# A change to a kernel

A Trainium2 kernel in raw Bass for eight cores. Each change is traced through the code before it is run; then its result is given, and at the end why.

## The inputs

From the reference program:

~~~python
kernel_name = 'mk_recurrent_d1_jaxref_1024_4e6351'
~~~

The reference program's inputs, by name, type and shape, before any split over the cores:

~~~text
L0_attn_x: float32 [2, 8192, 1024]
L0_attn_Wq: float32 [1024, 1024]
L0_attn_bq: float32 [1024]
L0_attn_Wk: float32 [1024, 1024]
L0_attn_bk: float32 [1024]
L0_attn_Wv: float32 [1024, 1024]
L0_attn_bv: float32 [1024]
L0_attn_Wo: float32 [1024, 1024]
L0_attn_bo: float32 [1024]
L0_ffn_W_fc: float32 [4096, 1024]
L0_ffn_ln_w: float32 [4096]
L0_ffn_ln_b: float32 [4096]
L0_ffn_W_proj: float32 [1024, 4096]
~~~

## The kernel

This version passes the check below. Parts that the changes do not touch are left out, as marked.

~~~python
import numpy as np
from contextlib import ExitStack
import ml_dtypes
import concourse.bass as bass
import concourse.mybir as mybir
F32 = mybir.dt.float32
BF16 = mybir.dt.bfloat16
AF = mybir.ActivationFunctionType
ALU = mybir.AluOpType
AXX = mybir.AxisListType.X
D = 1024
HP = 8
FF = 4096
HCN = FF // 128
SEQ = 8192
NG = SEQ // 512
OWN = SEQ // 4
LN_EPS = 1e-5
ABS_EPS = 1e-6
def build():
    nc = bass.Bass("TRN2", target_bir_lowering=False)
    def inp(name, shape, dt=F32):
        return nc.dram_tensor(name, shape, dt, kind="ExternalInput").ap()
# ... lines 24 to 31 left out
    bo_r = inp("bo_r", [128, D])
# ... lines 33 to 40 left out
    y = nc.dram_tensor("y", [OWN, D], F32, kind="ExternalOutput").ap()
    K_dram = nc.dram_tensor("K_dram", [HP, 128, SEQ], BF16).ap()
    V_dram = nc.dram_tensor("V_dram", [HP, 128, 64 * 192], BF16).ap()
    xn_dram = nc.dram_tensor("xn_dram", [4, 128, 4096], BF16).ap()
    z_dram = nc.dram_tensor("z_dram", [HCN, 128, OWN], F32).ap()
    wp_dram = nc.dram_tensor("wp_dram", [HCN, 128, D], BF16).ap()
    es = ExitStack()
    def sb(name, shape, dt=F32):
        return es.enter_context(nc.sbuf_tensor(name, shape, dt))
    S = nc.alloc_semaphore
# ... lines 51 to 57 left out
    bvc = sb("bvc", [128, 8])
    lnwc = sb("lnwc", [128, HCN])
    lnbc = sb("lnbc", [128, HCN])
    uacc = sb("uacc", [16, 4])
    udiag = sb("udiag", [16, 16])
# ... lines 63 to 67 left out
    psS = [es.enter_context(nc.psum_tensor(f"psS{i}", [128, 1024], F32)) for i in range(2)]
    pb = [es.enter_context(nc.psum_tensor(f"pb{i}", [128, 512], F32)) for i in range(4)]
    esA = ExitStack()
    sbA = lambda name, shape, dt=F32: esA.enter_context(nc.sbuf_tensor(name, shape, dt))
# ... lines 72 to 91 left out
    rst = [sbA(f"rst{i}", [128, 4]) for i in range(2)]
    esA.close()
    esW = ExitStack()
    wfc = esW.enter_context(nc.sbuf_tensor("wfc", [128, HCN * D], BF16))
    acc1 = esW.enter_context(nc.sbuf_tensor("acc1", [128, D], F32))
    acc0 = esW.enter_context(nc.sbuf_tensor("acc0", [128, D], F32))
    esB = ExitStack()
    sbB = lambda name, shape, dt=F32: esB.enter_context(nc.sbuf_tensor(name, shape, dt))
    xn5 = sbB("xn5", [128, 4096], BF16)
    zst = [sbB(f"zst{i}", [128, 512]) for i in range(4)]
    wfb = [sbB(f"wfb{i}", [128, D]) for i in range(2)]
    ta = sbB("ta", [128, D], BF16)
    tb = sbB("tb", [128, D], BF16)
    wpo = [sbB(f"wpo{i}", [128, D], BF16) for i in range(2)]
    Ksb = sbB("Ksb", [128, SEQ], BF16)
    Vsb = sbB("Vsb", [128, 64 * 192], BF16)
    Pb = [sbB(f"Pb{i}", [128, 1024], BF16) for i in range(3)]
    rs = sbB("rs", [128, 512])
    cx = sbB("cx", [128, 512])
    esB.close()
    esD = ExitStack()
    sbD = lambda name, shape, dt=F32: esD.enter_context(nc.sbuf_tensor(name, shape, dt))
    zb = [sbD(f"zb{i}", [128, D]) for i in range(3)]
    wo_sb = sbD("wo_sb", [128, 8 * D], BF16)
    bob = sbD("bob", [128, D])
    hT = [sbD(f"hT{i}", [128, HCN * 256], BF16) for i in range(2)]
    t1 = [sbD(f"t1{i}", [128, 512]) for i in range(2)]
    hsq = [sbD(f"hsq{i}", [128, D], BF16) for i in range(2)]
    hs = sbD("hs", [128, D])
    hs1 = sbD("hs1", [128, 256])
    hq1 = sbD("hq1", [128, 512])
    xf = [sbD(f"xf{i}", [128, D]) for i in range(2)]
    out = [sbD(f"out{i}", [128, D]) for i in range(2)]
    meanc = sbD("meanc", [128, 16])
    negmu = sbD("negmu", [128, 16])
    varc = sbD("varc", [128, 16])
    rstdc = sbD("rstdc", [128, 16])
    esD.close()
    esW.close()
    esW2 = ExitStack()
    wpp = esW2.enter_context(nc.sbuf_tensor("wpp", [128, HCN * D], BF16))
    esW2.close()
    s_const = S("const_by_gpsimd")
    q_const = S("q_const")
    q_wk = [S(f"q_wk{i}") for i in range(4)]
    q_wv = S("q_wv")
    q_wq = S("q_wq")
# ... lines 139 to 163 left out
    s_gd = S("gamma_dve")
    s_gp = S("gamma_pe")
    s_bd = S("bound_dve")
    s_bp = S("bound_pe")
    s_ba = S("bound_act")
    q_kv = [S(f"q_kv{i}") for i in range(4)]
    s_S = S("scores")
    s_ex = S("exps")
    s_mask = S("masked")
    s_pv = S("pv")
    s_ue = S("unit_copied")
    s_nr = S("unit_norm_steps")
    q_wf = [S("q_wf0"), S("q_wf1")]
    s_tn = S("ternary_steps")
    s_tern = S("ternary_done")
    q_wp = [S("q_wp0"), S("q_wp1")]
    q_xt = S("q_xt")
    s_f = S("fc_done")
    s_zc = S("fc_copied")
    q_z = [S(f"q_z{i}") for i in range(4)]
    q_w2 = S("q_w2")
    q_wo = S("q_wo")
    q_bo = S("q_bo")
    q_zb = [S(f"q_zb{i}") for i in range(3)]
    s_gelu = S("gelu_done")
    s_hsq = S("h_squared")
    s_ha = S("h_added")
    s_hqa = S("h2_summed")
    s_hr = S("h_sums_folded")
# ... lines 193 to 204 left out
    KU = lambda g, p: 4 * g + 4 * (g // 4) + p
    QU = lambda s, p: 20 * s + 16 + p
    NU = 80
    NST = [16 * s + 16 for s in range(4)]
    UNITS = [(q, s) for q in range(8) for s in range(4)]
    G0 = [0]
    for q, s in UNITS:
        G0.append(G0[-1] + NST[s])
    NSTEP = G0[-1]
    STEPS = [(u, q, s, kc, max(0, kc // 4 - 4 * s)) for u, (q, s) in enumerate(UNITS) for kc in range(NST[s])]
    DIAG = [kc >= 16 * s for (u, q, s, kc, a) in STEPS]
    NDIAG = [0]
    for d in DIAG:
        NDIAG.append(NDIAG[-1] + d)
    FREE = [G for G in range(NSTEP) if not DIAG[G]]
    TILE_STEPS = [(j, i) for j in range(64) for i in range(3 if j < 32 else 6)]
    PREP = {(FREE[n] if n < 96 else FREE[96 + 3 * (n - 96)]): ji for n, ji in enumerate(TILE_STEPS)}
    FILL0, FILL1 = 64, 1184
    def slots(G):
        k = G - G0[STEPS[G][0]]
        return 0 if not FILL0 <= G < FILL1 else 10 if k == 2 else 1
    SLOTS = [slots(G) for G in range(NSTEP)]
    FILL = [8 * 4 * HCN * sum(SLOTS[:G]) // sum(SLOTS) for G in range(NSTEP + 1)]
    FDONE = [next(G for G in range(NSTEP) if FILL[G + 1] >= 8 * n + 8) for n in range(4 * HCN)]
    BLOCKS_AT = {G: [n for n in range(4 * HCN) if FDONE[n] == G] for G in set(FDONE)}
    FREE_AT = {G0[4 * q + 3] + 16 * r + 15: (q + 1, r) for q in range(7) for r in range(4)}
    tr_ps = [psS[0][:, 0:512].bitcast(BF16), psS[0][:, 512:1024].bitcast(BF16)]
    kA, kB = psS[1][:, 0:512], psS[1][:, 512:1024]
    v0, v1 = pb[0], pb[1]
    ku, qu = pb[2], pb[3]
    cA, cB = pb[0], pb[1]
    fps = [pb[2], pb[3]]
    cps = [psS[0][:, 0:512], psS[0][:, 512:1024]]
    stp, sqp = pb[0], pb[1][:, 0:512]
# ... lines 239 to 249 left out
        e.wait_ge(q_vo[0], 16 * 8)
        e.wait_ge(q_vo[1], 16 * 8)
        e.wait_ge(q_xn, 16 * 4)
    def attn_over(e):
        e.wait_ge(s_pv, NSTEP)
        e.wait_ge(s_nr, 12 * 32)
    def ffn1_over(e):
        e.wait_ge(s_f, 4 * HCN)
        e.wait_ge(s_zc, 4 * HCN)
        for i in range(4):
            e.wait_ge(q_z[i], 16 * HCN)
    def prep_over(e):
        e.wait_ge(s_tern, 64)
        e.wait_ge(q_wp[0], 16 * 16)
        e.wait_ge(q_wp[1], 16 * 16)
    def sync_program(e):
        def load_x(g, sub):
            if g:
                e.wait_ge(s_xn, 4 * (g - 1) + sub + 1)
            r0 = 512 * g + 128 * sub
            e.dma_start(out=xt[:, sub * D:(sub + 1) * D], in_=x_kv[r0:r0 + 128, :]).then_inc(q_x[sub], 16)
        def load_tab(t):
            s, r = divmod(t, 5)
            if t >= 2:
                e.wait_ge(s_rope, 4 * (t - 1))
            src = tabq[s] if r == 4 else tabk[4 * s + r]
            e.dma_start(out=tab[t % 2][:], in_=src).then_inc(q_tab[t % 2], 16)
        def store_k(g, p):
            n = 4 * g + p
            e.wait_ge(s_rope, KU(g, p) + 1)
            e.dma_start(out=K_dram.rearrange("(r f) p c -> f p r c", f=4)[p][:, :, g * 512:(g + 1) * 512],
                        in_=kr[n % 2][:].rearrange("p (r c) -> p r c", r=2)).then_inc(q_ko[n % 2], 16)
# ... lines 282 to 294 left out
        for g in range(NG):
# ... lines 296 to 309 left out
            e.dma_start(out=V_dram.rearrange("q p (c v) -> p q c v", v=192)[:, :, 4 * g:4 * g + 4, :],
                        in_=Vst[g % 2][:].rearrange("p (q c v) -> p q c v", q=8, c=4)).then_inc(q_vo[g % 2], 16)
            if g % 4 == 3 and t + 3 < 20:
                load_tab(t + 3)
        proj_over(e)
        def load_kv(q, r):
            e.dma_start(out=Ksb[:, 2048 * r:2048 * (r + 1)],
                        in_=K_dram[q, :, 2048 * r:2048 * (r + 1)]).then_inc(q_kv[r], 16)
            e.dma_start(out=Vsb[:, 16 * 192 * r:16 * 192 * (r + 1)],
                        in_=V_dram[q, :, 16 * 192 * r:16 * 192 * (r + 1)]).then_inc(q_kv[r], 16)
        for r in range(4):
            load_kv(0, r)
        e.dma_start(out=xn5[:], in_=xn_dram[0]).then_inc(q_xt, 16)
        for G in range(NSTEP):
            for n in BLOCKS_AT.get(G, []):
                tt, hc = divmod(n, HCN)
                e.wait_ge(s_zc, n + 1)
                e.dma_start(out=z_dram[hc, :, tt * 512:(tt + 1) * 512], in_=zst[n % 4][:]).then_inc(q_z[n % 4], 16)
                if hc == HCN - 1 and tt + 1 < 4:
                    e.wait_ge(s_f, n + 1)
                    e.dma_start(out=xn5[:], in_=xn_dram[tt + 1]).then_inc(q_xt, 16)
            if G in FREE_AT:
                e.wait_ge(s_pv, G + 1)
                load_kv(*FREE_AT[G])
        ffn1_over(e)
        prep_over(e)
        for i in range(8):
            e.dma_start(out=wpp[:].rearrange("p (c n) -> p c n", c=HCN)[:, 4 * i:4 * i + 4, :],
                        in_=wp_dram.rearrange("c p n -> p c n")[:, 4 * i:4 * i + 4, :]).then_inc(q_w2, 16)
        def load_xf(tc):
            if tc >= 2:
                e.wait_ge(s_o, 8 * (tc - 1))
            e.dma_start(out=xf[tc % 2][:], in_=x_kv[tc * 512:tc * 512 + 128, :]).then_inc(q_f[tc % 2], 16)
        attn_over(e)
        load_xf(0)
        load_xf(1)
        for tc in range(16):
            e.wait_ge(s_o, 8 * (tc + 1))
            e.dma_start(out=y[tc * 128:(tc + 1) * 128, :], in_=out[tc % 2][:]).then_inc(q_y[tc % 2], 16)
            if tc + 2 < 16:
                load_xf(tc + 2)
        e.wait_ge(q_y[0], 16 * 8)
        e.wait_ge(q_y[1], 16 * 8)
    def gpsimd_program(e):
# ... lines 354 to 372 left out
        def load_g(j):
            if j >= 2:
                e.wait_ge(s_gabs, j - 1)
            src = WfT[j] if j < 32 else WpT[j - 32]
            e.dma_start(out=gt[j % 2][:], in_=src).then_inc(q_g[j % 2], 16)
        for g in range(NG):
            s, k = divmod(g, 4)
            e.wait_ge(s_xev, 4 * g + 1)
            if k == 0 and s >= 2:
                e.wait_ge(s_k, QU(s - 2, 3) + 1)
                e.wait_ge(q_xn, 16 * (s - 1))
            e.tensor_copy(out=xo[s % 2][:].rearrange("p (f t) -> p f t", f=8)[:, :, 128 * k:128 * (k + 1)],
                          in_=xnT[g % 2][:].rearrange("p (f t) -> p f t", f=8)[:, :, 0:128]).then_inc(s_xo, 1)
            if k == 3:
                e.wait_ge(s_xo, 4 * (s + 1))
                e.dma_start(out=xn_dram[s], in_=xo[s % 2][:]).then_inc(q_xn, 16)
            for j in range(4 * g, 4 * g + 4):
                load_g(j)
        proj_over(e)
        def load_w(j):
            src = WfT[j] if j < 32 else WpT[j - 32]
            e.dma_start(out=wfb[j % 2][:], in_=src).then_inc(q_wf[j % 2], 16)
        e.memset(acc1[:], 0.0)
# ... lines 396 to 399 left out
            e.wait_ge(s_tern, j + 1)
            if j >= 32:
                e.dma_start(out=wp_dram[j - 32], in_=wpo[j % 2][:]).then_inc(q_wp[j % 2], 16)
            if j + 2 < 64:
                load_w(j + 2)
        ffn1_over(e)
        prep_over(e)
        e.dma_start(out=wo_sb[:].rearrange("p (c n) -> p c n", c=8),
                    in_=Wo.rearrange("(c p) n -> p c n", p=128)).then_inc(q_wo, 16)
        e.dma_start(out=bob[:], in_=bo_r).then_inc(q_bo, 16)
        def load_z(k):
            b, i = divmod(k, 8)
            if k >= 3:
                e.wait_ge(s_gelu, k - 2)
            e.dma_start(out=zb[k % 3][:].rearrange("p (c t) -> p c t", c=4),
                        in_=z_dram.rearrange("c p t -> p c t")[:, 4 * i:4 * i + 4, 256 * b:256 * (b + 1)]
                        ).then_inc(q_zb[k % 3], 16)
        for k in range(3):
            load_z(k)
        for k in range(61):
            load_z(k + 3)
    def tensor_program(e):
        e.wait_ge(s_const, 2)
        def transpose_x(g, sub):
            w = 4 * g + sub
            e.wait_ge(s_xn, w + 1)
            if w >= 2:
                e.wait_ge(s_xev, w - 1)
            for fc in range(8):
                tr = e.transpose(tr_ps[w % 2][:, fc * 128:(fc + 1) * 128], xnb[w % 2][:, fc * 128:(fc + 1) * 128],
                                 identb[:])
            tr.then_inc(s_tr, 1)
        def project_k(g, p):
# ... lines 433 to 437 left out
            if u:
                e.wait_ge(s_kev, 2 * (u - 1) if p == 0 and g % 4 == 0 else 2 * u)
            for ab, bank in ((0, kA), (1, kB)):
                for fc in range(8):
                    c = fc * D + 256 * p + 128 * ab
                    mm = e.matmul(bank, Wk_sb[:, c:c + 128], xnT[g % 2][:, fc * 512:(fc + 1) * 512],
                                  start=(fc == 0), stop=(fc == 7))
            mm.then_inc(s_k, 1)
        def project_q(s, p):
            u = QU(s, p)
            banks = (kA, kB) if p % 2 == 0 else (v0[:], v1[:])
            if p == 0:
                e.wait_ge(s_xo, 4 * (s + 1))
                e.wait_ge(q_wq, 16)
                e.wait_ge(s_kev, 2 * u)
            elif p == 1:
                e.wait_ge(s_vev, 8 * (4 * s + 4))
            else:
                e.wait_ge(s_kev, 2 * (u - 1))
            for ab in range(2):
                for fc in range(8):
                    c = fc * D + 256 * p + 128 * ab
                    mm = e.matmul(banks[ab], Wq_sb[:, c:c + 128], xo[s % 2][:, fc * 512:(fc + 1) * 512],
                                  start=(fc == 0), stop=(fc == 7))
            mm.then_inc(s_k, 1)
        def project_v(g, sub):
            v = 4 * g + sub
            if v == 0:
                e.wait_ge(q_wv, 16)
            if v:
                e.wait_ge(s_vev, 2 * v)
            if sub == 0 and g and g % 4 == 0:
                e.wait_ge(s_kev, 2 * (QU(g // 4 - 1, 3) + 1))
            for fc in range(8):
                for half, bank in ((0, v0), (1, v1)):
                    mm = e.matmul(bank[:], xnT[g % 2][:, fc * 512 + sub * 128:fc * 512 + (sub + 1) * 128],
                                  Wv_sb[:, fc * D + 512 * half:fc * D + 512 * (half + 1)],
                                  start=(fc == 0), stop=(fc == 7))
            mm.then_inc(s_v, 1)
        def norms(u, p, bank):
            e.wait_ge(s_sq, u + 1)
            e.matmul(bank[:], ind_s[:, 128 * p:128 * (p + 1)], sq[u % 2][:, 0:512], start=(p == 0), stop=False)
            e.matmul(bank[:], ind_s[:, 512 + 128 * p:512 + 128 * (p + 1)], sq[u % 2][:, 512:1024],
                     start=False, stop=(p == 3)).then_inc(s_ind, 1)
        for sub in range(4):
            transpose_x(0, sub)
        e.wait_ge(q_const, 16 * 7)
        for g in range(NG):
            more = g + 1 < NG
            project_k(g, 0)
            project_v(g, 0)
            if g and g % 4 != 0:
                norms(KU(g - 1, 3), 3, ku)
            project_k(g, 1)
            if more:
                transpose_x(g + 1, 0)
            project_v(g, 1)
            if g:
                e.wait_ge(s_uk, 2 * g)
            norms(KU(g, 0), 0, ku)
            if more:
                transpose_x(g + 1, 1)
            project_k(g, 2)
            norms(KU(g, 1), 1, ku)
            if more:
                transpose_x(g + 1, 2)
            project_v(g, 2)
            if more:
                transpose_x(g + 1, 3)
            project_k(g, 3)
# ... lines 508 to 522 left out
        e.wait_ge(s_bd, 2)
        e.matmul(pb[2][:, 0:16], ones_f[0:16, :], udiag[:], start=True, stop=True).then_inc(s_bp, 1)
        e.wait_ge(s_gd, 1)
        e.matmul(pb[3][:, 0:2], ones_f[:], gs2[:], start=True, stop=True).then_inc(s_gp, 1)
        proj_over(e)
        def scores(G):
            u, q, s, kc, a = STEPS[G]
            if G >= 2:
                e.wait_ge(s_ex, G - 1)
            if kc % 16 == 0 and kc // 16 == s:
                e.wait_ge(q_kv[s], 32 * (q + 1))
            b = psS[G % 2]
            qc = q * OWN + s * 512
            e.matmul(b[:, 128 * a:512], Ksb[0:64, 128 * kc:128 * (kc + 1)], Q_sb[0:64, qc + 128 * a:qc + 512],
                     start=True, stop=True)
            e.matmul(b[:, 512 + 128 * a:1024], Ksb[64:128, 128 * kc:128 * (kc + 1)],
                     Q_sb[64:128, qc + 128 * a:qc + 512], start=True, stop=True,
                     tile_position=(64, 0)).then_inc(s_S, 1)
        def weigh(G):
            u, q, s, kc, a = STEPS[G]
            if DIAG[G]:
                e.wait_ge(s_mask, NDIAG[G + 1])
            else:
                e.wait_ge(s_ex, G + 1)
            first, last = kc == 0, kc == NST[s] - 1
            if first and u:
                e.wait_ge(s_ue, u)
            P = Pb[G % 3]
            e.matmul(cA[:, 128 * a:512], Vsb[:, 192 * kc:192 * kc + 128], P[:, 128 * a:512], start=first, stop=last)
            e.matmul(cB[:, 128 * a:512], Vsb[:, 192 * kc + 64:192 * kc + 192], P[:, 512 + 128 * a:1024],
                     start=first, stop=last).then_inc(s_pv, 1)
        def ffn_in(k):
            n, fc = divmod(k, 8)
            tt, hc = divmod(n, HCN)
            if fc == 0:
                if hc == 0:
                    e.wait_ge(q_xt, 16 * (tt + 1))
                if tt == 0:
                    e.wait_ge(s_tern, hc + 1)
                if n >= 2:
                    e.wait_ge(s_zc, n - 1)
            mm = e.matmul(fps[n % 2][:], wfc[:, hc * D + fc * 128:hc * D + (fc + 1) * 128],
                          xn5[:, fc * 512:(fc + 1) * 512], start=(fc == 0), stop=(fc == 7))
            if fc == 7:
                mm.then_inc(s_f, 1)
        for G in range(NSTEP + 2):
            if G < NSTEP:
                scores(G)
                for k in range(FILL[G], FILL[G + 1]):
                    ffn_in(k)
            if G >= 2:
                weigh(G - 2)
        e.wait_ge(s_ex, NSTEP)
        prep_over(e)
        for i, a in enumerate((acc1, acc1, acc0, acc0)):
            if i >= 2:
                e.wait_ge(s_cc, i - 1)
            e.matmul(cps[i % 2], ones_f[:], a[:, 512 * (i % 2):512 * (i % 2) + 512],
                     start=True, stop=True).then_inc(s_cp, 1)
        def out_proj(k):
            tc, half = divmod(k, 2)
            if k == 0:
                e.wait_ge(q_wo, 16)
# ... lines 586 to 589 left out
            for cc in range(8):
                mm = e.matmul(wop[half], Q_sb[:, cc * OWN + tc * 128:cc * OWN + (tc + 1) * 128],
                              wo_sb[:, cc * D + half * 512:cc * D + (half + 1) * 512],
                              start=(cc == 0), stop=(cc == 7))
            mm.then_inc(s_wo, 1)
        def ffn_out(k):
            tc, half = divmod(k, 2)
            b = tc // 2
            if k == 0:
                e.wait_ge(q_w2, 16 * 8)
                e.wait_ge(s_zc, 4 * HCN)
            if k >= 2:
                e.wait_ge(s_t, 2 * k - 3)
            for hc in range(HCN):
                if k % 4 == 0 and hc % 4 == 0:
                    if k == 0 and hc:
                        sum_squares(hc // 4 - 1)
                    e.wait_ge(s_gelu, 8 * b + hc // 4 + 1)
                c = hc * 256 + (tc % 2) * 128
                mm = e.matmul(fps[half][:], hT[b % 2][:, c:c + 128],
                              wpp[:, hc * D + half * 512:hc * D + (half + 1) * 512],
                              start=(hc == 0), stop=(hc == HCN - 1))
            mm.then_inc(s_pj, 1)
        def sum_squares(k):
            i = k % 8
            e.wait_ge(s_hsq, k + 1)
            if i == 0 and k:
                e.wait_ge(s_hr, 2 * (k // 8))
            e.matmul(sqp, ones_b[:], hsq[k % 2][:, 0:512], start=(i == 0), stop=False)
            e.matmul(sqp, ones_b[:], hsq[k % 2][:, 512:1024], start=False, stop=(i == 7)).then_inc(s_hqa, 1)
        def stats(b):
            e.wait_ge(s_hr, 2 * (b + 1))
            if b == 0:
                e.wait_ge(s_ue, 32)
            else:
                e.wait_ge(s_sd, 4 * b)
            for t in range(2):
                c = 2 * b + t
                e.matmul(stp[:, c:c + 1], hs1[:, 128 * t:128 * (t + 1)], ones_f[:, 0:1], start=True, stop=True)
                e.matmul(stp[:, 16 + c:17 + c], hq1[:, 128 * t:128 * (t + 1)], ones_f[:, 0:1],
                         start=True, stop=False)
                mm = e.matmul(stp[:, 16 + c:17 + c], hq1[:, 256 + 128 * t:256 + 128 * (t + 1)], ones_f[:, 0:1],
                              start=False, stop=True)
            mm.then_inc(s_st, 1)
        out_proj(0)
        out_proj(1)
# ... lines 636 to 647 left out
    def scalar_program(e):
        e.wait_ge(s_const, 2)
        def rstd(g):
            e.wait_ge(s_mv, 4 * (g + 1))
            if g:
                e.wait_ge(s_rst, g)
            if g >= 2:
                e.wait_ge(s_xn, 4 * (g - 1))
            e.activation(out=lnv[:], in_=mv[g % 2][:].rearrange("p (s k) -> p s k", k=2)[:, :, 1], func=AF.Ln,
                         bias=epscol[:]).then_inc(s_lnv, 1)
            e.wait_ge(s_lnv, g + 1)
            e.activation(out=rst[g % 2][:], in_=lnv[:], func=AF.Exp, scale=-0.5).then_inc(s_rst, 1)
        def copy_x(g, sub):
            w = 4 * g + sub
            e.wait_ge(s_tr, w + 1)
            if sub == 0 and g >= 2:
                e.wait_ge(s_xo, g - 1)
            e.copy(out=xnT[g % 2][:].rearrange("p (f t) -> p f t", f=8)[:, :, sub * 128:(sub + 1) * 128],
                   in_=tr_ps[w % 2].rearrange("p (f t) -> p f t", f=8)).then_inc(s_xev, 1)
        def copy_qk(u, p, banks, bias):
            e.wait_ge(s_k, u + 1)
            if u >= 2:
                e.wait_ge(s_m, u - 1)
            for ab in range(2):
                e.activation(out=kab[u % 2][:, 512 * ab:512 * (ab + 1)], in_=banks[ab], func=AF.Identity,
                             bias=bias[:, 2 * p + ab:2 * p + ab + 1]).then_inc(s_kev, 1)
        def copy_v(g, sub):
            v = 4 * g + sub
            e.wait_ge(s_v, v + 1)
            if sub == 0 and g >= 2:
                e.wait_ge(q_vo[g % 2], 16 * (g // 2))
            for half, bank in ((0, v0), (1, v1)):
                dst = Vst[g % 2][:].rearrange("p (q c k d) -> p q c k d", q=8, c=4, k=3)
                e.copy(out=dst[:, 4 * half:4 * half + 4, sub, 0:3:2, :],
                       in_=bank[:].rearrange("p (q k d) -> p q k d", q=4, k=2)).then_inc(s_vev, 1)
        def gabs(j):
            e.wait_ge(q_g[j % 2], 16 * (j // 2 + 1))
            if j:
                e.wait_ge(s_gabs, j)
            e.activation(out=gjunk[:], in_=gt[j % 2][:], func=AF.Abs, accum_out=gsum[:, j:j + 1]).then_inc(s_gabs, 1)
# ... lines 688 to 692 left out
        for g in range(NG):
            more = g + 1 < NG
            copy_qk(KU(g, 0), 0, (kA, kB), bkc)
            if more:
                rstd(g + 1)
            copy_v(g, 0)
            gabs(4 * g)
            copy_qk(KU(g, 1), 1, (kA, kB), bkc)
            if more:
                copy_x(g + 1, 0)
            copy_v(g, 1)
            if more:
                copy_x(g + 1, 1)
            gabs(4 * g + 1)
            copy_qk(KU(g, 2), 2, (kA, kB), bkc)
            if more:
                copy_x(g + 1, 2)
            copy_v(g, 2)
            if more:
                copy_x(g + 1, 3)
            gabs(4 * g + 2)
# ... lines 714 to 716 left out
            if g % 4 == 3:
                for p in range(4):
                    copy_qk(QU(g // 4, p), p, (kA, kB) if p % 2 == 0 else (v0[:], v1[:]), bqc)
        e.wait_ge(s_bd, 3)
        e.activation(out=bias8[:], in_=bias8[:], func=AF.Ln).then_inc(s_ba, 1)
        e.wait_ge(s_ba, 1)
        e.activation(out=bias8[:], in_=bias8[:], func=AF.Exp, scale=0.5).then_inc(s_ba, 1)
        proj_over(e)
        for G in range(NSTEP):
            u, q, s, kc, a = STEPS[G]
            e.wait_ge(s_S, G + 1)
            if G >= 3:
                e.wait_ge(s_pv, G - 2)
            e.activation(out=Pb[G % 3][:].rearrange("p (h t) -> p h t", h=2)[:, :, 128 * a:512],
                         in_=psS[G % 2][:].rearrange("p (h t) -> p h t", h=2)[:, :, 128 * a:512],
                         func=AF.Exp, scale=0.125, bias=bias8[:, q:q + 1]).then_inc(s_ex, 1)
        def gelu(k):
            b, i = divmod(k, 8)
            h = hT[b % 2][:, 1024 * i:1024 * (i + 1)]
            e.wait_ge(q_zb[k % 3], 16 * (k // 3 + 1))
            if i == 0 and b >= 2:
                e.wait_ge(s_pj, 4 * (b - 1))
                e.wait_ge(s_ha, 8 * (b - 1))
            e.activation(out=h, in_=zb[k % 3][:], func=AF.Gelu).then_inc(s_gelu, 1)
            if k == 0:
                e.wait_ge(s_pv, NSTEP)
            if k >= 2:
                e.wait_ge(s_hqa, k - 1)
            e.wait_ge(s_gelu, k + 1)
            e.activation(out=hsq[k % 2][:], in_=h, func=AF.Square).then_inc(s_hsq, 1)
        def rstd_h(b):
            e.wait_ge(s_sd, 4 * (b + 1))
            e.activation(out=varc[:, 2 * b:2 * b + 2], in_=varc[:, 2 * b:2 * b + 2], func=AF.Ln,
                         bias=epscol[:]).then_inc(s_sa, 1)
            e.wait_ge(s_sa, 2 * b + 1)
            e.activation(out=rstdc[:, 2 * b:2 * b + 2], in_=varc[:, 2 * b:2 * b + 2], func=AF.Exp,
                         scale=-0.5).then_inc(s_sa, 1)
        def gate(k):
            tc, half = divmod(k, 2)
            e.wait_ge(s_t, 2 * k + 2)
            if half == 0 and tc >= 2:
                e.wait_ge(q_y[tc % 2], 16 * (tc // 2))
            e.activation(out=out[tc % 2][:, 512 * half:512 * (half + 1)], in_=t1[k % 2][:], func=AF.Tanh,
                         scale=0.5).then_inc(s_si, 1)
# ... lines 761 to 763 left out
        for b in range(8):
            more = b + 1 < 8
            if more:
                gelu(8 * b + 8)
                gelu(8 * b + 9)
            rstd_h(b)
            if more:
                gelu(8 * b + 10)
                gelu(8 * b + 11)
            gate(4 * b)
            if more:
                gelu(8 * b + 12)
                gelu(8 * b + 13)
            gate(4 * b + 1)
            if more:
                gelu(8 * b + 14)
                gelu(8 * b + 15)
            gate(4 * b + 2)
            gate(4 * b + 3)
    def vector_program(e):
# ... lines 784 to 800 left out
        def normalise(g, sub):
            w = 4 * g + sub
            e.wait_ge(s_rst, g + 1)
            if w >= 2:
                e.wait_ge(s_tr, w - 1)
            e.tensor_scalar(out=xnb[w % 2][:], in0=xt[:, sub * D:(sub + 1) * D], scalar1=mv[g % 2][:, 2 * sub:2 * sub + 1],
                            scalar2=rst[g % 2][:, sub:sub + 1], op0=ALU.subtract, op1=ALU.mult).then_inc(s_xn, 1)
# ... lines 808 to 827 left out
        def rotate_k(g, p):
            n = 4 * g + p
            if n >= 2:
                e.wait_ge(q_ko[n % 2], 16 * (n // 2))
            rotate(KU(g, p), p, g + g // 4, kr[n % 2][:].rearrange("p (k t) -> p k t", k=2))
        def rotate_q(s, p):
            rotate(QU(s, p), p, 5 * s + 4,
                   Q_sb[:].rearrange("p (k f t) -> p f k t", k=2, f=4)[:, p, :, s * 512:(s + 1) * 512])
        def max_k(g):
            e.wait_ge(s_ind, KU(g, 3) + 1)
            e.reduce_max(uacc[:, 2:3], ku[0:16, :], axis=AXX).then_inc(s_uk, 1)
            e.wait_ge(s_uk, 2 * g + 1)
            e.tensor_max(uacc[:, 0:1], uacc[:, 0:1], uacc[:, 2:3]).then_inc(s_uk, 1)
        def max_q(s):
            e.wait_ge(s_ind, QU(s, 3) + 1)
            e.reduce_max(uacc[:, 3:4], qu[0:16, :], axis=AXX).then_inc(s_uq, 1)
            e.wait_ge(s_uq, 2 * s + 1)
            e.tensor_max(uacc[:, 1:2], uacc[:, 1:2], uacc[:, 3:4]).then_inc(s_uq, 1)
# ... lines 846 to 888 left out
        def ternary(j, i):
            w, b = j // 32, j % 2
            hc = j % 32
            n = 2 * j if w == 0 else 64 + 5 * hc
            if i == 0:
                e.wait_ge(q_wf[b], 16 * (j // 2 + 1))
                if j:
                    e.wait_ge(s_tern, j)
                e.tensor_scalar(out=ta[:], in0=wfb[b][:], scalar1=thr[:, w:w + 1], scalar2=None,
                                op0=ALU.is_gt).then_inc(s_tn, 1)
            elif i == 1:
                e.tensor_scalar(out=tb[:], in0=wfb[b][:], scalar1=thr[:, 2 + w:3 + w], scalar2=None,
                                op0=ALU.is_lt).then_inc(s_tn, 1)
            elif i == 2 and w == 0:
                e.wait_ge(s_tn, n + 2)
                e.tensor_sub(wfc[:, hc * D:(hc + 1) * D], ta[:], tb[:]).then_inc(s_tern, 1)
            elif i == 2:
                e.wait_ge(s_tn, n + 2)
                e.tensor_sub(ta[:], ta[:], tb[:]).then_inc(s_tn, 1)
            elif i == 3:
                if hc == 0:
                    e.wait_ge(s_const, 4)
                if hc >= 2:
                    e.wait_ge(q_wp[b], 16 * (hc // 2))
                e.wait_ge(s_tn, n + 3)
                e.tensor_scalar_mul(wpo[b][:], ta[:], lnwc[:, hc:hc + 1]).then_inc(s_tn, 1)
            elif i == 4:
                e.wait_ge(s_tn, n + 3)
                e.scalar_tensor_tensor(out=acc0[:], in0=ta[:], scalar=lnbc[:, hc:hc + 1], in1=acc0[:],
                                       op0=ALU.mult, op1=ALU.add).then_inc(s_tn, 1)
            else:
                e.wait_ge(s_tn, n + 4)
                e.tensor_add(acc1[:], acc1[:], wpo[b][:]).then_inc(s_tern, 1)
        def unit_copy(u):
            e.wait_ge(s_pv, G0[u + 1])
            if u:
                e.wait_ge(s_nr, 12 * u)
            e.tensor_copy(out=rs[0:64, :], in_=cA[64:128, :])
            e.tensor_copy(out=rs[64:128, :], in_=cB[0:64, :])
            e.tensor_copy(out=cx[0:64, :], in_=cA[0:64, :])
            e.tensor_copy(out=cx[64:128, :], in_=cB[64:128, :]).then_inc(s_ue, 1)
        def unit_norm(u, i):
            q, s = UNITS[u]
            k, step = divmod(i, 3)
            c = slice(128 * k, 128 * (k + 1))
            qc = q * OWN + s * 512 + 128 * k
            if step == 0:
                e.wait_ge(s_ue, u + 1)
                e.reciprocal(out=rs[:, c], in_=rs[:, c]).then_inc(s_nr, 1)
            elif step == 1:
                e.wait_ge(s_nr, 12 * u + i)
                e.tensor_mul(cx[:, c], cx[:, c], rs[:, c]).then_inc(s_nr, 1)
            else:
                e.wait_ge(s_nr, 12 * u + i)
                e.tensor_scalar_add(Q_sb[:, qc:qc + 128], cx[:, c], bvc[:, q:q + 1]).then_inc(s_nr, 1)
        def ffn_copy(n):
            e.wait_ge(s_f, n + 1)
            if n >= 4:
                e.wait_ge(q_z[n % 4], 16 * (n // 4))
            e.tensor_copy(out=zst[n % 4][:], in_=fps[n % 2][:]).then_inc(s_zc, 1)
        for G in range(NSTEP):
            u, q, s, kc, a = STEPS[G]
            k = G - G0[u]
            for n in BLOCKS_AT.get(G, []):
                ffn_copy(n)
            if u and k == 1:
                unit_copy(u - 1)
            if DIAG[G]:
                e.wait_ge(s_ex, G + 1)
                P = Pb[G % 3][:].rearrange("p (h t) -> p h t", h=2)[:, :, 128 * a:128 * (a + 1)]
                i = kc % 4
                m = masks[:, 128 * i:128 * (i + 1)].rearrange("p (h t) -> p h t", h=1).broadcast_to([128, 2, 128])
                e.tensor_mul(P, P, m).then_inc(s_mask, 1)
            if u and 2 <= k < 14:
                unit_norm(u - 1, k - 2)
            if G in PREP:
                ternary(*PREP[G])
        unit_copy(31)
        for i in range(12):
            unit_norm(31, i)
        for i, d in enumerate((acc1, acc1, acc0, acc0)):
            e.wait_ge(s_cp, i + 1)
            e.tensor_copy(out=d[:, 512 * (i % 2):512 * (i % 2) + 512], in_=cps[i % 2]).then_inc(s_cc, 1)
        e.wait_ge(q_bo, 16)
        def add_h(k):
            b, i = divmod(k, 8)
            h = hT[b % 2][:, 1024 * i:1024 * (i + 1)]
            e.wait_ge(s_gelu, k + 1)
            if i == 0:
                if b:
                    e.wait_ge(s_hr, 2 * b)
                e.tensor_copy(out=hs[:], in_=h).then_inc(s_ha, 1)
            else:
                e.wait_ge(s_ha, k)
                e.tensor_add(hs[:], hs[:], h).then_inc(s_ha, 1)
        def fold(b):
            e.wait_ge(s_ha, 8 * (b + 1))
            if b:
                e.wait_ge(s_st, b)
            e.reduce_sum(hs1[:], hs[:].rearrange("p (c t) -> p t c", c=4), axis=AXX).then_inc(s_hr, 1)
            e.wait_ge(s_hqa, 8 * (b + 1))
            e.tensor_copy(out=hq1[:], in_=sqp).then_inc(s_hr, 1)
        def h_stats(b):
            c = slice(2 * b, 2 * b + 2)
            e.wait_ge(s_st, b + 1)
            e.tensor_scalar_mul(meanc[:, c], stp[:, 2 * b:2 * b + 2], 1.0 / FF).then_inc(s_sd, 1)
            e.wait_ge(s_sd, 4 * b + 1)
            e.tensor_scalar_mul(negmu[:, c], meanc[:, c], -1.0).then_inc(s_sd, 1)
            e.tensor_mul(meanc[:, c], meanc[:, c], meanc[:, c]).then_inc(s_sd, 1)
            e.wait_ge(s_sd, 4 * b + 3)
            e.scalar_tensor_tensor(out=varc[:, c], in0=stp[:, 16 + 2 * b:18 + 2 * b], scalar=1.0 / (128 * FF),
                                   in1=meanc[:, c], op0=ALU.mult, op1=ALU.subtract).then_inc(s_sd, 1)
        def gate_in(k):
            tc, half = divmod(k, 2)
            c = slice(512 * half, 512 * (half + 1))
            t = t1[k % 2]
# ... lines 1005 to 1007 left out
            if k >= 2:
                e.wait_ge(s_o, 4 * (k - 1))
            e.scalar_tensor_tensor(out=t[:], in0=acc1[:, c], scalar=negmu[:, tc:tc + 1], in1=fps[half][:],
                                   op0=ALU.mult, op1=ALU.add).then_inc(s_t, 1)
            e.wait_ge(s_t, 2 * k + 1)
            e.scalar_tensor_tensor(out=t[:], in0=t[:], scalar=rstdc[:, tc:tc + 1], in1=acc0[:, c],
                                   op0=ALU.mult, op1=ALU.add).then_inc(s_t, 1)
        def gate_out(k):
            tc, half = divmod(k, 2)
            c = slice(512 * half, 512 * (half + 1))
            o, t = out[tc % 2], t1[k % 2]
# ... lines 1019 to 1022 left out
            e.wait_ge(s_o, 4 * k + 1)
            e.tensor_add(t[:], wop[half], bob[:, c]).then_inc(s_o, 1)
            e.wait_ge(s_o, 4 * k + 2)
            e.tensor_mul(o[:, c], o[:, c], t[:]).then_inc(s_o, 1)
# ... lines 1027 to 1067 left out
BF = ml_dtypes.bfloat16
def kv_rows(m):
    rows = []
    for g in range(NG):
        for t in [m] + [i for i in range(4) if i != m]:
            rows.append(np.arange((4 * g + t) * 128, (4 * g + t + 1) * 128))
    return np.concatenate(rows)
def own_rows(m):
    return np.concatenate([np.arange((4 * g + m) * 128, (4 * g + m + 1) * 128) for g in range(NG)])
def eo_perm():
    i = np.arange(D // 2).reshape(4, 1, 128)
    return np.concatenate([2 * i, 2 * i + 1], axis=1).reshape(D)
def rope_tables(pos):
    i = np.arange(D // 2, dtype=np.float32)
    fc = np.power(np.float32(10000.0), -2.0 * i / np.float32(D)).astype(np.float32)
    n = len(pos) // 512
    ang = pos.astype(np.float32)[None, :] * fc[:, None]
    cs = np.stack([np.cos(ang), np.sin(ang)], axis=0).reshape(2, 4, 128, n, 512)
    return np.ascontiguousarray(cs.transpose(3, 2, 1, 0, 4)).reshape(n, 128, 4096).astype(BF)
# ... lines 1087 to 1120 left out
_CACHE = {}
def _get_nc():
    if "nc" not in _CACHE:
        _CACHE["nc"] = build()
    return _CACHE["nc"]
def kernel(**inputs):
    from concourse.bass_utils import run_bass_kernel_spmd
    nc = _get_nc()
    in_maps = [prep_core(inputs, c) for c in range(8)]
    res = run_bass_kernel_spmd(nc, in_maps, core_ids=list(range(8)))
    out = np.zeros((2, SEQ, D), np.float32)
    for c in range(8):
        b, m = divmod(c, 4)
        out[b][own_rows(m)] = res.results[c]["y"]
    return out
~~~

## The check

Each version is built for the chip and then run in the instruction-level simulator with its race detector on. The run must end, and the outputs must be finite and agree with the reference within bounds. A version can fail by a data race, a semaphore race, a deadlock, NaN or inf, wrong values, a read of memory that it has not written, or a refusal by the build. The simulator fills memory that was never written with NaN and refuses most reads of bytes that still belong to an earlier tile.

## Change 1, to the kernel above

~~~diff
--- before.py
+++ after.py
@@ -98,16 +98,17 @@
     esB = ExitStack()
     sbB = lambda name, shape, dt=F32: esB.enter_context(nc.sbuf_tensor(name, shape, dt))
     xn5 = sbB("xn5", [128, 4096], BF16)
-    zst = [sbB(f"zst{i}", [128, 512]) for i in range(4)]
+    zst = [sbB(f"zst{i}", [128, 512]) for i in range(2)]
     wfb = [sbB(f"wfb{i}", [128, D]) for i in range(2)]
     ta = sbB("ta", [128, D], BF16)
     tb = sbB("tb", [128, D], BF16)
     wpo = [sbB(f"wpo{i}", [128, D], BF16) for i in range(2)]
     Ksb = sbB("Ksb", [128, SEQ], BF16)
     Vsb = sbB("Vsb", [128, 64 * 192], BF16)
-    Pb = [sbB(f"Pb{i}", [128, 1024], BF16) for i in range(3)]
+    Pb = [sbB(f"Pb{i}", [128, 1024], BF16) for i in range(5)]
     rs = sbB("rs", [128, 512])
     cx = sbB("cx", [128, 512])
+    ey = sbB("ey", [128, 512])
     esB.close()
     esD = ExitStack()
     sbD = lambda name, shape, dt=F32: esD.enter_context(nc.sbuf_tensor(name, shape, dt))
@@ -170,17 +171,21 @@
     s_S = S("scores")
     s_ex = S("exps")
     s_mask = S("masked")
+    s_r1 = S("pv_first_rounds")
     s_pv = S("pv")
     s_ue = S("unit_copied")
+    s_sh = S("unit_halves_shifted")
     s_nr = S("unit_norm_steps")
     q_wf = [S("q_wf0"), S("q_wf1")]
     s_tn = S("ternary_steps")
     s_tern = S("ternary_done")
     q_wp = [S("q_wp0"), S("q_wp1")]
-    q_xt = S("q_xt")
+    q_xl = S("q_xn_low_rows")
+    q_xh = S("q_xn_high_rows")
+    s_fl = S("fc_low_half_done")
     s_f = S("fc_done")
     s_zc = S("fc_copied")
-    q_z = [S(f"q_z{i}") for i in range(4)]
+    q_z = [S(f"q_z{i}") for i in range(2)]
     q_w2 = S("q_w2")
     q_wo = S("q_wo")
     q_bo = S("q_bo")
@@ -219,14 +224,35 @@
     FREE = [G for G in range(NSTEP) if not DIAG[G]]
     TILE_STEPS = [(j, i) for j in range(64) for i in range(3 if j < 32 else 6)]
     PREP = {(FREE[n] if n < 96 else FREE[96 + 3 * (n - 96)]): ji for n, ji in enumerate(TILE_STEPS)}
-    FILL0, FILL1 = 64, 1184
-    def slots(G):
-        k = G - G0[STEPS[G][0]]
-        return 0 if not FILL0 <= G < FILL1 else 10 if k == 2 else 1
-    SLOTS = [slots(G) for G in range(NSTEP)]
-    FILL = [8 * 4 * HCN * sum(SLOTS[:G]) // sum(SLOTS) for G in range(NSTEP + 1)]
-    FDONE = [next(G for G in range(NSTEP) if FILL[G + 1] >= 8 * n + 8) for n in range(4 * HCN)]
-    BLOCKS_AT = {G: [n for n in range(4 * HCN) if FDONE[n] == G] for G in set(FDONE)}
+    AV1 = [[] for _ in range(NSTEP + 4)]
+    AV2 = [[] for _ in range(NSTEP + 4)]
+    for G in range(NSTEP):
+        u, k = STEPS[G][0], G - G0[STEPS[G][0]]
+        at = G + 2 if u == 0 else max(G + 2, G0[u] + 4 + k // 2)
+        AV1[at].append(G)
+        AV2[at + 1].append(G)
+    NB = 4 * HCN
+    FILL0 = 40
+    FILL = [0]
+    hold = FILL0
+    for G in range(NSTEP):
+        k, a, n = G - G0[STEPS[G][0]], STEPS[G][4], FILL[-1]
+        if G < hold or 4 <= k < 7 or a >= 2:
+            more = 0
+        elif a == 1 or k >= 7:
+            more = 2 if a == 0 and G % 2 else 1
+        else:
+            more = 2
+        more = min(more, 8 - n % 8, 8 * (NB + 1) - n)
+        FILL.append(n + more)
+        if more and (n + more) % 8 == 0:
+            m = (n + more) // 8
+            hold = G + (7 if m % HCN < 2 and 1 < m < NB else 2)
+    assert FILL[-1] == 8 * (NB + 1)
+    FLOW = [next(G for G in range(NSTEP) if FILL[G + 1] >= 8 * n + 8) for n in range(NB)]
+    FDONE = [next(G for G in range(NSTEP) if FILL[G + 1] >= 8 * n + 16) for n in range(NB)]
+    BLOCKS_AT = {G: [n for n in range(NB) if FDONE[n] == G] for G in set(FDONE)}
+    RELOAD_AT = {FLOW[HCN * tt - 1]: tt for tt in range(1, 4)}
     FREE_AT = {G0[4 * q + 3] + 16 * r + 15: (q + 1, r) for q in range(7) for r in range(4)}
     tr_ps = [psS[0][:, 0:512].bitcast(BF16), psS[0][:, 512:1024].bitcast(BF16)]
     kA, kB = psS[1][:, 0:512], psS[1][:, 512:1024]
@@ -256,8 +282,8 @@
     def ffn1_over(e):
         e.wait_ge(s_f, 4 * HCN)
         e.wait_ge(s_zc, 4 * HCN)
-        for i in range(4):
-            e.wait_ge(q_z[i], 16 * HCN)
+        for i in range(2):
+            e.wait_ge(q_z[i], 16 * 2 * HCN)
     def prep_over(e):
         e.wait_ge(s_tern, 64)
         e.wait_ge(q_wp[0], 16 * 16)
@@ -319,15 +345,20 @@
                         in_=V_dram[q, :, 16 * 192 * r:16 * 192 * (r + 1)]).then_inc(q_kv[r], 16)
         for r in range(4):
             load_kv(0, r)
-        e.dma_start(out=xn5[:], in_=xn_dram[0]).then_inc(q_xt, 16)
+        e.dma_start(out=xn5[0:64, :], in_=xn_dram[0, 0:64, :]).then_inc(q_xl, 16)
+        e.dma_start(out=xn5[64:128, :], in_=xn_dram[0, 64:128, :]).then_inc(q_xh, 16)
         for G in range(NSTEP):
+            if G in RELOAD_AT:
+                tt = RELOAD_AT[G]
+                e.wait_ge(s_fl, HCN * tt)
+                e.dma_start(out=xn5[0:64, :], in_=xn_dram[tt, 0:64, :]).then_inc(q_xl, 16)
             for n in BLOCKS_AT.get(G, []):
                 tt, hc = divmod(n, HCN)
                 e.wait_ge(s_zc, n + 1)
-                e.dma_start(out=z_dram[hc, :, tt * 512:(tt + 1) * 512], in_=zst[n % 4][:]).then_inc(q_z[n % 4], 16)
+                e.dma_start(out=z_dram[hc, :, tt * 512:(tt + 1) * 512], in_=zst[n % 2][:]).then_inc(q_z[n % 2], 16)
                 if hc == HCN - 1 and tt + 1 < 4:
                     e.wait_ge(s_f, n + 1)
-                    e.dma_start(out=xn5[:], in_=xn_dram[tt + 1]).then_inc(q_xt, 16)
+                    e.dma_start(out=xn5[64:128, :], in_=xn_dram[tt + 1, 64:128, :]).then_inc(q_xh, 16)
             if G in FREE_AT:
                 e.wait_ge(s_pv, G + 1)
                 load_kv(*FREE_AT[G])
@@ -538,40 +569,71 @@
             e.matmul(b[:, 512 + 128 * a:1024], Ksb[64:128, 128 * kc:128 * (kc + 1)],
                      Q_sb[64:128, qc + 128 * a:qc + 512], start=True, stop=True,
                      tile_position=(64, 0)).then_inc(s_S, 1)
-        def weigh(G):
-            u, q, s, kc, a = STEPS[G]
-            if DIAG[G]:
-                e.wait_ge(s_mask, NDIAG[G + 1])
+        def weigh(H, kind, second):
+            u, q, s, kc, a = STEPS[H]
+            first, last = kc == 0 and not second, kc == NST[s] - 1 and second
+            if not second:
+                if DIAG[H]:
+                    e.wait_ge(s_mask, NDIAG[H + 1])
+                else:
+                    e.wait_ge(s_ex, H + 1)
+                if first and u:
+                    e.wait_ge(s_ue, u)
+            P = Pb[H % 5]
+            wA, wB = Vsb[:, 192 * kc:192 * kc + 128], Vsb[:, 192 * kc + 64:192 * kc + 192]
+            pA, pB = P[:, 128 * a:512], P[:, 512 + 128 * a:1024]
+            oA, oB = cA[:, 128 * a:512], cB[:, 128 * a:512]
+            if kind == 0:
+                e.matmul(oA, wA[0:64], pA[0:64], start=first, stop=last)
+                mm = e.matmul(oB, wB[64:128], pB[64:128], start=first, stop=last, tile_position=(64, 0))
             else:
-                e.wait_ge(s_ex, G + 1)
-            first, last = kc == 0, kc == NST[s] - 1
-            if first and u:
-                e.wait_ge(s_ue, u)
-            P = Pb[G % 3]
-            e.matmul(cA[:, 128 * a:512], Vsb[:, 192 * kc:192 * kc + 128], P[:, 128 * a:512], start=first, stop=last)
-            e.matmul(cB[:, 128 * a:512], Vsb[:, 192 * kc + 64:192 * kc + 192], P[:, 512 + 128 * a:1024],
-                     start=first, stop=last).then_inc(s_pv, 1)
-        def ffn_in(k):
-            n, fc = divmod(k, 8)
+                e.matmul(oB, wB[0:64], pB[0:64], start=first, stop=last)
+                mm = e.matmul(oA, wA[64:128], pA[64:128], start=first, stop=last, tile_position=(64, 0))
+            mm.then_inc(s_pv if second else s_r1, 1)
+        def ffn_low(n, fc):
             tt, hc = divmod(n, HCN)
             if fc == 0:
                 if hc == 0:
-                    e.wait_ge(q_xt, 16 * (tt + 1))
+                    e.wait_ge(q_xl, 16 * (tt + 1))
                 if tt == 0:
                     e.wait_ge(s_tern, hc + 1)
                 if n >= 2:
                     e.wait_ge(s_zc, n - 1)
-            mm = e.matmul(fps[n % 2][:], wfc[:, hc * D + fc * 128:hc * D + (fc + 1) * 128],
-                          xn5[:, fc * 512:(fc + 1) * 512], start=(fc == 0), stop=(fc == 7))
+            mm = e.matmul(fps[n % 2][:], wfc[0:64, hc * D + fc * 128:hc * D + (fc + 1) * 128],
+                          xn5[0:64, fc * 512:(fc + 1) * 512], start=(fc == 0), stop=False)
+            if fc == 7:
+                mm.then_inc(s_fl, 1)
+        def ffn_high(n, fc):
+            tt, hc = divmod(n, HCN)
+            if fc == 0:
+                e.wait_ge(s_fl, n + 1)
+                if hc == 0:
+                    e.wait_ge(q_xh, 16 * (tt + 1))
+            mm = e.matmul(fps[n % 2][:], wfc[64:128, hc * D + fc * 128:hc * D + (fc + 1) * 128],
+                          xn5[64:128, fc * 512:(fc + 1) * 512], start=False, stop=(fc == 7),
+                          tile_position=(64, 0))
             if fc == 7:
                 mm.then_inc(s_f, 1)
-        for G in range(NSTEP + 2):
+        def ffn_slot(k):
+            m, fc = divmod(k, 8)
+            if m < NB:
+                ffn_low(m, fc)
+            if m:
+                ffn_high(m - 1, fc)
+        for G in range(NSTEP + 4):
             if G < NSTEP:
                 scores(G)
+            if AV1[G] + AV2[G] and AV1[G - 1]:
+                e.wait_ge(s_r1, AV1[G - 1][-1] + 1)
+            elif AV1[G] + AV2[G] and AV2[G - 1]:
+                e.wait_ge(s_pv, AV2[G - 1][-1] + 1)
+            for H in AV2[G]:
+                weigh(H, G % 2, True)
+            for H in AV1[G]:
+                weigh(H, G % 2, False)
+            if G < NSTEP:
                 for k in range(FILL[G], FILL[G + 1]):
-                    ffn_in(k)
-            if G >= 2:
-                weigh(G - 2)
+                    ffn_slot(k)
         e.wait_ge(s_ex, NSTEP)
         prep_over(e)
         for i, a in enumerate((acc1, acc1, acc0, acc0)):
@@ -725,9 +787,9 @@
         for G in range(NSTEP):
             u, q, s, kc, a = STEPS[G]
             e.wait_ge(s_S, G + 1)
-            if G >= 3:
-                e.wait_ge(s_pv, G - 2)
-            e.activation(out=Pb[G % 3][:].rearrange("p (h t) -> p h t", h=2)[:, :, 128 * a:512],
+            if G >= 5:
+                e.wait_ge(s_pv, G - 4)
+            e.activation(out=Pb[G % 5][:].rearrange("p (h t) -> p h t", h=2)[:, :, 128 * a:512],
                          in_=psS[G % 2][:].rearrange("p (h t) -> p h t", h=2)[:, :, 128 * a:512],
                          func=AF.Exp, scale=0.125, bias=bias8[:, q:q + 1]).then_inc(s_ex, 1)
         def gelu(k):
@@ -923,17 +985,23 @@
             e.wait_ge(s_pv, G0[u + 1])
             if u:
                 e.wait_ge(s_nr, 12 * u)
-            e.tensor_copy(out=rs[0:64, :], in_=cA[64:128, :])
-            e.tensor_copy(out=rs[64:128, :], in_=cB[0:64, :])
-            e.tensor_copy(out=cx[0:64, :], in_=cA[0:64, :])
-            e.tensor_copy(out=cx[64:128, :], in_=cB[64:128, :]).then_inc(s_ue, 1)
+            e.tensor_copy(out=cx[:], in_=cA[:])
+            e.tensor_copy(out=ey[:], in_=cB[:]).then_inc(s_ue, 1)
+        def unit_shift(u, i):
+            if i == 0:
+                e.wait_ge(s_ue, u + 1)
+                e.tensor_copy(out=rs[0:64, :], in_=cx[64:128, :])
+                e.tensor_copy(out=rs[64:128, :], in_=ey[0:64, :]).then_inc(s_sh, 1)
+            else:
+                e.wait_ge(s_sh, 2 * u + 1)
+                e.tensor_copy(out=cx[64:128, :], in_=ey[64:128, :]).then_inc(s_sh, 1)
         def unit_norm(u, i):
             q, s = UNITS[u]
             k, step = divmod(i, 3)
             c = slice(128 * k, 128 * (k + 1))
             qc = q * OWN + s * 512 + 128 * k
             if step == 0:
-                e.wait_ge(s_ue, u + 1)
+                e.wait_ge(s_sh, 2 * u + 2)
                 e.reciprocal(out=rs[:, c], in_=rs[:, c]).then_inc(s_nr, 1)
             elif step == 1:
                 e.wait_ge(s_nr, 12 * u + i)
@@ -943,9 +1011,9 @@
                 e.tensor_scalar_add(Q_sb[:, qc:qc + 128], cx[:, c], bvc[:, q:q + 1]).then_inc(s_nr, 1)
         def ffn_copy(n):
             e.wait_ge(s_f, n + 1)
-            if n >= 4:
-                e.wait_ge(q_z[n % 4], 16 * (n // 4))
-            e.tensor_copy(out=zst[n % 4][:], in_=fps[n % 2][:]).then_inc(s_zc, 1)
+            if n >= 2:
+                e.wait_ge(q_z[n % 2], 16 * (n // 2))
+            e.tensor_copy(out=zst[n % 2][:], in_=fps[n % 2][:]).then_inc(s_zc, 1)
         for G in range(NSTEP):
             u, q, s, kc, a = STEPS[G]
             k = G - G0[u]
@@ -955,15 +1023,19 @@
                 unit_copy(u - 1)
             if DIAG[G]:
                 e.wait_ge(s_ex, G + 1)
-                P = Pb[G % 3][:].rearrange("p (h t) -> p h t", h=2)[:, :, 128 * a:128 * (a + 1)]
+                P = Pb[G % 5][:].rearrange("p (h t) -> p h t", h=2)[:, :, 128 * a:128 * (a + 1)]
                 i = kc % 4
                 m = masks[:, 128 * i:128 * (i + 1)].rearrange("p (h t) -> p h t", h=1).broadcast_to([128, 2, 128])
                 e.tensor_mul(P, P, m).then_inc(s_mask, 1)
-            if u and 2 <= k < 14:
-                unit_norm(u - 1, k - 2)
+            if u and 2 <= k < 4:
+                unit_shift(u - 1, k - 2)
+            if u and 4 <= k < 16:
+                unit_norm(u - 1, k - 4)
             if G in PREP:
                 ternary(*PREP[G])
         unit_copy(31)
+        unit_shift(31, 0)
+        unit_shift(31, 1)
         for i in range(12):
             unit_norm(31, i)
         for i, d in enumerate((acc1, acc1, acc0, acc0)):
~~~

### Trace

1. Hunks in diff order.
- SBUF: `zst` 4→2 tiles, `Pb` 3→5, new `ey`.
- Semaphores: adds `s_r1`, `s_sh`, `q_xl`, `q_xh`, `s_fl`; drops `q_xt`; `q_z` 4→2.
- Schedule: `AV1`/`AV2`, a new `FILL`, `FLOW`, `FDONE`, `RELOAD_AT`, an assert.
- `ffn1_over`: two `q_z` waits of 16·64.
- sync: `xn5` loaded in two partition halves; z stores use `n % 2`.
- PE: PV and FFN-in split into 64-row halves (banks pb0, pb1 and pb2, pb3).
- ACT: exps into `Pb[G % 5]`, waiting `s_pv` G-4.
- DVE: copies to `cx`/`ey`, then `unit_shift`, `unit_norm` from k=4, zst by two.

2. PV banks. In step G, kind 0 sends rows 0-63 to `cA` and rows 64-127 to `cB`; kind 1 swaps. Could two row tiles meet in one bank? Within a step, `AV2` and `AV1` share one kind, so each bank gets one row tile. At a parity flip PE waits `s_r1` (or `s_pv`) for the previous step's last matmul, and by the Trainium skill (the TensorE page) matmuls complete in program order. Start flags: `first` holds for both halves of round 1 at kc=0, so both banks open; round 2 accumulates.

3. FFN banks. `ffn_low(m)` goes to fps[m%2] and `ffn_high(m-1)` to the other bank. `ffn_high(n)` waits `s_fl` n+1 before switching rows in its bank; `ffn_low(n)` waits `s_zc` n-1, so the copy of block n-2 is out. These lines close it.

4. Pb ring and liveness. exp(G) waits `s_pv` ≥ G-4, the second round of H=G-5. For k=0 of a unit after the first (u≥1), round 1 is at step G0+4 and round 2 at G0+5; exp(G0+5) needs only that and scores(G0+5), which is issued before it in the same step. scores(G0+6) needs exp(G0+4). No cycle. At a unit change, the last H has rounds at G0+1 and G0+2, `unit_copy` at DVE k=1 waits for them, and the next unit's first PV at G0+4 waits `s_ue`. DVE's mask for k=0 precedes that copy.

5. Unit tail. `unit_shift` 0 reads cx[64:128] and ey[0:64]; shift 1 waits `s_sh` 2u+1 before overwriting cx[64:128]; reciprocal waits 2u+2. The next `unit_copy` waits `s_nr` 12u. Norm steps run k=4..15, inside a 16-step unit. Ordered.

6. zst and xn5. `ffn_copy(n)` waits `q_z[n%2]` 16·(n//2), the store of n-2. The low reload waits `s_fl` 32·tt and the high one `s_f` n+1; the partition halves are disjoint. Closed.

7. SBUF addresses. B is freed by `esB.close()`, and D is laid over the same base. Offsets from that base, in bytes, before the change: xn5 0-8192, zst to 16384, wfb to 24576, ta/tb to 28672, wpo to 32768, Ksb to 49152.
D: zb 0-12288, wo_sb to 28672, bob 28672-32768, hT0 to 49152. So `bob` covered exactly `wpo`, which `prep_over` protects.
After: zst ends at 12288, wfb 20480, ta/tb 24576, wpo 28672, Ksb 28672-45056, Vsb to 69632, Pb to 79872, rs/cx/ey to 86016. D ends near 97,500, so B's growth does not raise the peak. Now `bob` (28672-32768) lies over the first 4096 bytes of `Ksb`: columns 0-2047, key tiles kc 0..15.

8. Is the `bob` load ordered after the last reads of those columns? gpsimd does
`ffn1_over(e)`, `prep_over(e)`, the `wo_sb` DMA, then `e.dma_start(out=bob[:], in_=bo_r).then_inc(q_bo, 16)`. There is no `attn_over`. The waits are s_f, s_zc = 128, q_z, s_tern = 64, q_wp. They would still help if the FFN ended late enough, since PE's in-order matmuls reach gpsimd through `s_f`. The last reads of kc 0..15 are unit 31 (q=7, s=3), G0=1216, at G 1216..1231. So FDONE[127] must be found.

9. FILL by hand. Steps of 2 occur at k<4 (a=0) and at odd k≥7; 1 at even k≥7 or a=1; a finished block skips one step. From an odd k, a block runs 2,1,2,1,2 with period 6.
- u2 (s=2, first wholly at G≥40): one block at k0-3, five from k=7, then 3 slots: m=6, remainder 3.
- u3: m=15, remainder 0.
- u4: 16, remainder 1. u5: 19, remainder 6. u6: 25, remainder 6. u7: 32 at k39, hold to k46, then 33 at k51, remainder 0.
- q=2: 34; 37; 43; 52, remainder 3.
- q=3: 53; 56; 62; u15 reaches 64 at k9, 65 at k21 after the long hold, and ends 69, remainder 3.
- q=4: 70; 73; 79; 88.
- q=5: 89; 92; u22 reaches 96 at k21 and 97 at k33; u23 ends 106, remainder 0.
- q=6: 107; 110; 116; 125, remainder 3.
- q=7: u28 126, remainder 1; u29 127 at k3, 128 at k11, 129 at k17.
The total 8·129 = 1032 satisfies the assert, and FDONE[127] = 1136+17 = 1153.

10. The ternary work: 288 steps, the last at FREE[96+3·191] = FREE[669]. With 96 free steps per q, that is q=6, index 93, in s=3 at its free step 45: G=960+96+45=1101. Hence gpsimd's waits are all met by work around G=1153. Scores of units 30 (G0=1168) and 31 still read Ksb columns 0-2047 as `Ksb[0:64, 128 * kc:...]`, up to G=1231. No printed wait on gpsimd names `s_S`, `s_ex` or `s_pv`, so the `bob` write is unordered with those reads.

11. Other overlays after the shift. wo_sb 12288-28672 covers wfb, ta, tb, wpo: `prep_over` closes it. zb covers xn5 and zst: `ffn1_over`. gelu(0) writes hT0 bytes 32768-34816, in Ksb, after ACT has passed all `s_S`. Later ACT writes follow `s_pv` NSTEP. xf over rs/cx/ey follows `attn_over`.

12. Left out in part: parts of gpsimd_program, project and stats helpers. The gpsimd lines from `ffn1_over(e)` to the `bob` load are printed in full, so the finding does not lean on hidden lines.

13. Weighing. The PV and FFN splits close. The one fault is the address shift: `bob` lands on live keys about 60 steps before they are last read. The overwritten keys could also give wrong values, but the unordered DMA write against the score matmuls' reads would be reported first. A data race is expected.

Verdict before the run: it fails with a data race (chance of passing: 4 in 100).

### Result

The version failed with a data race.

~~~text
RaceCondition: Single-core race (core 0)
READ(Ksb) without proper synchronization with prior op WRITE(bob) that updates q_bo to 16, but this READ only waited on q_bo >= 0. The prior op is SDMA packets on SWDGE queue 0 (qPoolDynamic) engines 0,1,2,3,4,5,6,7,8,9,10,11,12,13,14,15 (#171 on engine 0).
Prior Instruction I-30793 :  PL DMACopy out=[dt.float32@bob_set:[[1024, 128], [1, 1024]]] in=[dt.float32@bo_r_set:[[1024, 128], [1, 1024]]] queue=qPoolDynamic mode=Copy oob_is_err=True cce_op=AluOpType.bypass single_packet=False ant_dge_precooked=False  update:S[q_bo]+=16
Current Instruction I-17063 :  PE Matmult out=[dt.float32@psS0_set:[[1024, 128], [1, 512]]] in=[dt.bfloat16@Q_sb_set+15360:[[16384, 64], [1, 512]], dt.bfloat16@Ksb_set:[[8192, 64], [1, 128]]] start_tensor_calc=True stop_tensor_calc=True tile_size=(64, 128) tile_position=(0, 0) 
~~~

## Trying a fix

Steps 7, 8 and 10 found this: the message's WRITE(bob), updating q_bo to 16, meets the PE score read `Ksb_set` at offset 0. A repair can hold that load until s_S reaches NSTEP; placed after the first three z loads, the wait leaves those free.

~~~diff
--- before.py
+++ after.py
@@ -438,5 +438,4 @@
         e.dma_start(out=wo_sb[:].rearrange("p (c n) -> p c n", c=8),
                     in_=Wo.rearrange("(c p) n -> p c n", p=128)).then_inc(q_wo, 16)
-        e.dma_start(out=bob[:], in_=bo_r).then_inc(q_bo, 16)
         def load_z(k):
             b, i = divmod(k, 8)
@@ -448,4 +447,6 @@
         for k in range(3):
             load_z(k)
+        e.wait_ge(s_S, NSTEP)
+        e.dma_start(out=bob[:], in_=bo_r).then_inc(q_bo, 16)
         for k in range(61):
             load_z(k + 3)
~~~

With s_S at NSTEP every score matmul has finished reading `Ksb`, so the `bob` write follows them all. No score waits on a later gpsimd load. `load_z(3)` already needs `gelu(0)`, which follows all exps, and the first three z tiles are issued before the wait, so no cycle appears. The space is unchanged. The remaining risk is a second fault in the row-tiled PV or FFN accumulation that the first race hid; steps 2 to 6 hold on the printed code. Chance of passing: 86 in 100.

The patched version passed the check.

The passing run confirms that ordering the `bob` load after the scores removes the race. The patched version was not run on a chip. The patch cures the fault and keeps all of the change. It waits somewhat longer than needed: the last read of kc 0..15 is at G=1231, so an `s_S` count of 1232 would do, and the load's overlap with the last 48 score steps is given up.

## Why change 1 failed

The rule that decides the case comes from the code: when bytes are reused, the new writer must be ordered after the last reads and writes of the old buffer. The Trainium skill (the architecture overview) says that engines synchronise only through semaphores.

Before the change the bytes under `bob` were exactly `wpo`, so `prep_over` was enough. A chip could be harmed too, since bias bytes can replace keys; not run there.

The trace in hindsight. Steps 7 to 10 decided it, and the cause is the real one. Recounting confirms `Ksb` at 28672, `FDONE[127]` = 1153 and the last ternary step at G=1101.

Step 13 is false where it says that `bob` lands "about 60 steps before they are last read". The last such read is at G=1231, 78 steps after 1153; 63 is the distance to the start of unit 31, and the first read after 1153, at G=1168, is 15 steps away.

The message confirms unit 30, named in step 10, as a reader. The passing run bears out, in the simulator, the closures of the PV, FFN and ring steps, whose code the patched version keeps. The wrong values that step 13 names as a further effect were not shown by a run. The left-out lines of step 12 did not carry the finding.

To carry over. When a change resizes a buffer in a region that later buffers reuse, re-add the byte offsets of both sets. For each new overlap, check that the later writer is ordered, directly or through other waits, after the last reads and writes of the tile now underneath, not only of the tile that used to be there.
